# A change to a kernel

A Trainium2 kernel in Tile. Each change is traced through the code before it is run; then its result is given, and at the end why.

## The kernel

This version passes the check below. Parts that the changes do not touch are left out, as marked.

~~~python
from contextlib import ExitStack
import concourse.bass as bass
import concourse.tile as tile
from concourse import mybir
from concourse.masks import make_identity
from concourse._compat import with_exitstack
F32 = mybir.dt.float32
BF16 = mybir.dt.bfloat16
F16 = mybir.dt.float16
FP8 = mybir.dt.float8e4
I32 = mybir.dt.int32
U32 = mybir.dt.uint32
# ... lines 13 to 15 left out
PSUM = bass.MemoryType.PSUM
P = 128
# ... lines 18 to 24 left out
def kernel_body(ctx: ExitStack, tc: tile.TileContext, ins: dict, out: bass.AP):
    nc = tc.nc
    x, adj = ins["x"], ins["adj"]
    B, N, D = x.shape
    NT = N // P
    BD = B * D
    NP = B // 2
    CW = 512
    NCH = N // CW
    TPC = CW // P
    HN = ins["L3_gnn_Wh"].shape[0]
    GN = 64
    GB = 32
    NG = P // GN
    GS = 5
# ... lines 40 to 48 left out
    QS = [(s, x[0]) for s in range(GS) for x in blocks_of(s)]
# ... lines 50 to 54 left out
    const = ctx.enter_context(tc.tile_pool(name="const", bufs=1))
    ident = const.tile([P, P], F32, name="ident")
# ... lines 57 to 79 left out
    def transposed(dst, src, psp):
        pt = psp.tile([P, NP, P], F32, name="pt")
# ... lines 82 to 85 left out
    main = fast.enter_context(tc.tile_pool(name="main", bufs=1))
# ... lines 87 to 124 left out
    X = main.tile([P, NT, B, D], F32, name="X")
# ... lines 126 to 133 left out
    src = main.tile([P, NT, GS, NG], U32, name="src")
# ... lines 135 to 139 left out
    DENSE = 8
# ... lines 141 to 154 left out
    wp = l0.enter_context(tc.tile_pool(name="l0w", bufs=1, reuse_waits="tile"))
# ... lines 156 to 158 left out
    aw = adj_.enter_context(tc.tile_pool(name="adjw", bufs=1, reuse_waits="tile"))
    ap_ = adj_.enter_context(tc.tile_pool(name="adjp", bufs=2, reuse_waits="tile"))
    aps = adj_.enter_context(tc.tile_pool(name="adjps", bufs=2, space=PSUM, reuse_waits="tile"))
    def load(it):
        at = ap_.tile([P, N], I32, name="at", bufs=3)
# ... lines 164 to 207 left out
    def node_products(t0, wk, ps):
# ... lines 209 to 211 left out
        for q in range(HALF):
# ... lines 213 to 217 left out
            ph = ps.tile([P, NP, P], F32, name="ph", bufs=3)
# ... lines 219 to 233 left out
        for q, ph in enumerate(held):
# ... lines 235 to 251 left out
    nc.vector.tensor_copy(ident_h, ident)
    before = aw.tile([P, P], F32, name="before")
    nc.gpsimd.iota(before, pattern=[[1, P]], base=0, channel_multiplier=-1, allow_small_or_imprecise_dtypes=True)
# ... lines 255 to 270 left out
    for c, ends_of in enumerate(([b for _, b in WINDOWS[:-1]], [a for a, _ in WINDOWS[1:]])):
# ... lines 272 to 276 left out
    for it in range(NT):
        at = ats.pop(it) if it in ats else load(it)
        nc.scalar.dma_start(X[:, it], x[:, it * P:(it + 1) * P, :].rearrange("b p d -> p b d"))
        on = ap_.tile([P, N], BF16, name="on")
        nc.scalar.activation(on, at, AF.Sign, bias=minus_half, accum_out=deg[:, it:it + 1])
# ... lines 282 to 284 left out
        for c in range(NCH if it < DENSE else 0):
            pt = aps.tile([P, TPC, P], F32, name="pt")
            for k in range(TPC):
                j0 = (c * TPC + k) * P
                nc.tensor.matmul(pt[:, k], on[:, j0:j0 + P], ident_bf, start=True, stop=True)
            nc.scalar.activation(ET[:, c * TPC:(c + 1) * TPC, it * P:(it + 1) * P], pt, AF.Relu, saturate=False)
# ... lines 291 to 315 left out
        nc.scalar.activation(apart, node_half, AF.Abs, scale=2.0, bias=ends[:, it:it + 1])
        nc.vector.tensor_scalar(SelT[:, it], apart, deg[:, it:it + 1], None, op0=ALU.is_lt, saturate=False)
        pl = plist[:, 1:1 + GS * NG * (SL + 1)].rearrange("p (g l) -> p g l", l=SL + 1)
        ps = plist[:, CW // 2:CW // 2 + GE].rearrange("p (s n) -> p s n", n=P)
        for s in range(GS):
# ... lines 321 to 323 left out
        for k in range(GN // GB):
            of = [q for q, x in enumerate(QS) if x[1] == k]
            nc.scalar.activation(Sel[:, it, :, of[0]:of[-1] + 1].rearrange("p g q n -> p q g n"),
                                 ps.rearrange("p s (g k n) -> p s g k n", k=GN // GB, n=GB)[:, FIRST_OF[k]:LAST_OF[k] + 1, :, k],
                                 AF.Copy, saturate=False)
        at_ = ap_.tile([P, GS, NG], F32, name="at_")
        nc.vector.tensor_tensor(at_, place.unsqueeze(2).to_broadcast(at_.shape),
                                pl[:, :, SL].rearrange("p (s g) -> p s g", g=NG), ALU.subtract)
        hit = ap_.tile([P, GS * NG, SL], F32, name="hit")
# ... lines 333 to 337 left out
        nc.vector.tensor_scalar(src[:, it], at_, -1.0, float(N), op0=ALU.mult, op1=ALU.add)
# ... lines 339 to 341 left out
    wk = l0.enter_context(tc.tile_pool(name="l0k", bufs=2, reuse_waits="tile"))
    ps_e = l0.enter_context(tc.tile_pool(name="l0pse", bufs=2, space=PSUM, reuse_waits="tile"))
    ps_o = l0.enter_context(tc.tile_pool(name="l0pso", bufs=3, space=PSUM, reuse_waits="tile"))
    ps_w = l0.enter_context(tc.tile_pool(name="l0psw", bufs=1, space=PSUM, reuse_waits="tile"))
    held, zs, stats = {}, {}, {}
    def fetch(it):
        hs = wk.tile([P, GS * NG, B, D], F32, name="hs")
        for s in range(GS):
            for g in range(NG):
                gather(hs[:, s * NG + g].rearrange("p b d -> p (b d)"), htab0, it, s, g)
        selTf = wk.tile([P, GE], F32, name="selTf")
        nc.scalar.activation(selTf, SelT[:, it], AF.Copy)
        self_ = wk.tile([P, NG, NQ, GB], F32, name="self_")
        nc.scalar.activation(self_, Sel[:, it], AF.Copy)
        s1g = wk.tile([P, NG, B], F32, name="s1g")
        nc.vector.tensor_tensor(s1g, S1[:, it].unsqueeze(1).to_broadcast(s1g.shape),
                                group.unsqueeze(2).to_broadcast(s1g.shape), ALU.mult)
        pe = ps_e.tile([P, GS, NG * B], F32, name="pe")
        for s in range(GS):
            nc.tensor.matmul(pe[:, s], selTf[:, s * P:(s + 1) * P], s1g.rearrange("p g b -> p (g b)"), start=True, stop=True)
        held[it] = hs, self_, pe
    def weights(it):
        hs, self_, pe = held[it]
        wm = wk.tile([P, GS * NG, B], F32, name="wm")
        nc.vector.tensor_tensor(wm, pe.rearrange("p s (g b) -> p (s g) b", b=B), hs[:, :, :, 0], ALU.add)
        w = ps_w.tile([P, GS * NG, B], F32, name="w")
# ... lines 368 to 371 left out
    def weigh(it):
# ... lines 373 to 375 left out
        for n, ss in enumerate(TOGETHER):
            for s in ss:
                own = slice(s * NG, (s + 1) * NG)
# ... lines 379 to 389 left out
    def divide(it):
# ... lines 391 to 394 left out
        for b in range(B):
            nc.scalar.activation(z[:, b], z[:, b], AF.Copy, scale=rd[:, b:b + 1])
# ... lines 397 to 411 left out
    def normalise(it):
        rstd, nmr = stats.pop(it)
        own = slice(it % 2 * B, it % 2 * B + B)
        normed([X[:, it]], (rstd[:, own], nmr[:, own]))
    engines = {mybir.EngineType.PE, mybir.EngineType.Activation, mybir.EngineType.DVE, mybir.EngineType.Pool}
    with tc.manual_schedule(engines=engines):
        fetch(0)
        for k in range(NT + 3):
            if k + 1 < NT:
                fetch(k + 1)
            if k < NT:
                weights(k)
            if 1 <= k <= NT:
                divide(k - 1)
# ... lines 426 to 438 left out
    with ExitStack() as l1:
        wp = l1.enter_context(tc.tile_pool(name="l1w", bufs=1, reuse_waits="tile"))
        wk = l1.enter_context(tc.tile_pool(name="l1k", bufs=2, reuse_waits="tile"))
        pa = l1.enter_context(tc.tile_pool(name="l1pa", bufs=8, space=PSUM, reuse_waits="tile"))
# ... lines 443 to 456 left out
        R = wp.tile([P, NT, 3, 2, 2, HB * D], BF16, name="R")
        AT_ONCE = 4
        def make_rows(t0, pw):
            fs = []
            for t in range(t0, t0 + AT_ONCE):
                f = pw.tile([P, B, D], F32, name="f", bufs=AT_ONCE + 1)
                nc.scalar.activation(f, X[:, t], AF.Exp, scale=w0, bias=bb)
                fs.append(f)
            for f in fs:
                nc.scalar.activation(f, f, AF.Ln, bias=ones_col)
            for t, f in zip(range(t0, t0 + AT_ONCE), fs):
# ... lines 468 to 474 left out
                pieces = [R[:, t, q].rearrange("p h a n -> p (h a n)") for q in range(3)]
                nc.gpsimd.tensor_copy(pieces[0], rf)
                rest = pw.tile([P, 2 * BD], F32, name="rest")
                nc.vector.tensor_tensor(rest, rf, pieces[0], ALU.subtract)
                nc.scalar.copy(pieces[1], rest)
                nc.gpsimd.tensor_tensor(pieces[2], rest, pieces[1], ALU.subtract)
# ... lines 481 to 499 left out
        FIRST = 3
        sums = {}
        with tc.tile_pool(name="l1r", bufs=2, reuse_waits="tile") as pw:
# ... lines 503 to 509 left out
        for it in range(FIRST):
            finish(it, sums[it])
        gk = l1.enter_context(tc.tile_pool(name="l1g", bufs=8, reuse_waits="tile"))
        quads = [(it, c) for it in range(NT - 1, DENSE - 1, -1) for c in range(len(TOGETHER))]
        rss, selfs = {}, {}
        def fetch(n):
            if n < len(quads):
                it, c = quads[n]
                rss[n] = {}
                for s in TOGETHER[c]:
                    for g in range(NG):
                        rss[n][s, g] = gk.tile([P, 2, BD], F32, name="rs")
                        gather(rss[n][s, g].rearrange("p h n -> p (h n)"), rtab, it, s, g)
# ... lines 523 to 536 left out
        fetch(0)
        fetch(1)
        steps = [(it, jt) for it in range(FIRST, DENSE) for jt in range(NT)]
        LATE, EARLY = 10, 4
        n = 0
        for k, (it, jt) in enumerate(steps):
# ... lines 543 to 547 left out
            while n < len(quads) and n * (len(steps) - LATE - EARLY) <= (k - LATE) * len(quads):
                add_edges(n)
                fetch(n + 2)
                n += 1
    xtab = dram.tile([N + 1, BD], F32, name="xtab")
    ytab = dram.tile([N + 1, BD], F32, name="ytab")
    no_row(xtab)
    no_row(ytab)
    f3w = fast.enter_context(tc.tile_pool(name="f3w", bufs=1, reuse_waits="tile"))
    recs = f3w.tile([P, NT, B], F32, name="recs")
    last_recs = f3w.tile([P, HN, B], F32, name="last_recs")
    RD = 2 * HN * NP
    recT = f3w.tile([RD, P], F32, name="recT")
    few = f3w.tile([RD, NT], F32, name="few")
    early = ExitStack()
# ... lines 563 to 569 stand in the diff
    xTs = {}
    mean_row = f3w.tile([P, P], F32, name="mean_row")
    nc.vector.memset(mean_row, 1.0 / (B * P))
    shift = f3w.tile([P, 1], F32, name="shift")
    keep = f3w.tile([P, 2], F32, name="keep")
    nc.vector.memset(keep[:, 0:1], 1.0)
    nc.vector.memset(keep[:, 1:2], 0.0)
    for k in range(2):
        nc.vector.memset(keep[k * D:k * D + 1, 0:1], 0.0)
# ... lines 579 to 586 stand in the diff
    AT = hp.tile([P, HN, P], F32, name="AT")
    WoT = hp.tile([P, HN, P], F32, name="WoT")
    blocks = {}
    def load_weights(h):
        wb = hp.tile([P, P], F32, name=f"wb{h}")
        nc.gpsimd.memset(wb, 0.0)
        ob = hp.tile([P, P], F32, name=f"ob{h}")
        nc.gpsimd.memset(ob, 0.0)
        for k in range(2):
            half = slice(k * D, (k + 1) * D)
            nc.sync.dma_start(wb[half, half], ins["L3_gnn_Wh"][h])
            nc.sync.dma_start(ob[half, half], ins["L3_gnn_Wo"][:, h * D:(h + 1) * D])
        blocks[h] = wb, ob
    def prepare(h):
        wb, ob = blocks[h]
        for k in range(2):
            half = slice(k * D, (k + 1) * D)
            nc.vector.tensor_scalar(wb[half, half], wb[half, half], wb[half, k * D:k * D + 1], None, op0=ALU.subtract)
        pg = misc([P, P])
        nc.tensor.matmul(pg, wb, wb, start=True, stop=True)
        nc.vector.tensor_copy(G[:, h], pg)
        pw = misc([P, 2, P])
        nc.tensor.transpose(pw[:, 0], wb, ident)
        nc.tensor.transpose(pw[:, 1], ob, ident)
# ... lines 611 to 614 left out
    self_sc = hp.tile([P, HN], F32, name="self_sc")
    def own_scores(h):
        pu = misc([P, NP * P])
        nc.tensor.matmul(pu, G[:, h], xTs[0], start=True, stop=True)
        nc.vector.scalar_tensor_tensor(pu, pu, 1.0, xTs[0], op0=ALU.mult, op1=ALU.mult, accum_out=self_sc[:, h:h + 1])
    def set_shifts():
        pm = misc([P, HN])
        nc.tensor.matmul(pm, mean_row, self_sc, start=True, stop=True)
        nc.vector.tensor_scalar(self_sc, pm, -1.0, LEVEL, op0=ALU.mult, op1=ALU.add)
        for h in range(HN):
            for k in range(2):
                row = slice(k * D, k * D + 1)
                nc.vector.tensor_copy(G[row, h, row], self_sc[row, h:h + 1])
    with ExitStack() as l2:
        wp = l2.enter_context(tc.tile_pool(name="l2w", bufs=1, reuse_waits="tile"))
        wk = l2.enter_context(tc.tile_pool(name="l2k", bufs=2, reuse_waits="tile"))
        ps_m = l2.enter_context(tc.tile_pool(name="l2pm", bufs=2, space=PSUM, reuse_waits="tile"))
        Wsn = wp.tile([P, 2, P], F32, name="Wsn")
        nc.gpsimd.memset(Wsn, 0.0)
        for k, w in enumerate(("L2_gnn_W_self", "L2_gnn_W_neigh")):
# ... lines 635 to 651 left out
        with ExitStack() as turned:
            tk = turned.enter_context(tc.tile_pool(name="l2t", bufs=2, reuse_waits="tile"))
            ps = turned.enter_context(tc.tile_pool(name="l2ps", bufs=2, space=PSUM, reuse_waits="tile"))
            pa = turned.enter_context(tc.tile_pool(name="l2py", bufs=2, space=PSUM, reuse_waits="tile"))
            for t in turns:
                xT = tk.tile([P, NP, P], F32, name="xT")
                transposed(xT, X[:, t], ps)
                py = pa.tile([P, NP, 2, P], F32, name="py")
                for p in range(NP):
                    nc.tensor.matmul(py[:, p].rearrange("p a n -> p (a n)"), xT[:, p],
# ... lines 662 to 664 left out
                nc.scalar.copy(y, py[:, :, 1])
# ... lines 666 to 671 left out
                nc.scalar.copy(mid, rest)
                nc.gpsimd.tensor_tensor(lo, rest, mid, ALU.subtract)
                nc.vector.tensor_tensor(X[:, t], X[:, t], over(b2, [P, B, D]), ALU.add)
        gk = l2.enter_context(tc.tile_pool(name="l2g", bufs=8, reuse_waits="tile"))
        pa = l2.enter_context(tc.tile_pool(name="l2pa", bufs=4, space=PSUM, reuse_waits="tile"))
        pz = l2.enter_context(tc.tile_pool(name="l2pz", bufs=2, space=PSUM, reuse_waits="tile"))
        sums, rss, selfs, shown = {}, {}, {}, []
# ... lines 679 to 689 left out
        def scaled(to, v, stats, k, b):
            rstd, nmr = stats
            own = slice(k * B + b, k * B + b + 1)
            nc.scalar.activation(to[:, b], v[:, b], AF.Identity, scale=rstd[:, own], bias=nmr[:, own])
        def both(v, stats, k, b, on_dve):
            rstd, nmr = stats
            for i, b_ in enumerate((b, b + 1, b + B // 2, b + B // 2 + 1)):
                own = slice(k * B + b_, k * B + b_ + 1)
# ... lines 698 to 704 left out
        def chain(ts, st, left):
# ... lines 706 to 709 left out
            for k, t in enumerate(ts):
# ... lines 711 to 732 left out
            for k, t in enumerate(ts):
# ... lines 734 to 775 left out
        def fetch(n):
            if n < len(quads):
                it, c = quads[n]
                rss[n] = {}
                for s in TOGETHER[c]:
                    for g in range(NG):
                        rss[n][s, g] = gk.tile([P, BD], F32, name="rs")
                        gather(rss[n][s, g], ytab, it, s, g)
# ... lines 784 to 794 left out
        beside = {**{2 + 4 * h: (prepare, h) for h in range(HN)}, 64: (turn_nodes, 0),
                  **{72 + 8 * h: (own_scores, h) for h in range(HN)}, 104: (set_shifts,)}
        steps = [(it, jt) for it in range(DENSE) for jt in range(NT)]
        LATE, EARLY = 18, 10
        engines = {mybir.EngineType.PE, mybir.EngineType.Activation, mybir.EngineType.DVE, mybir.EngineType.Pool}
        with tc.manual_schedule(engines=engines):
            fetch(0)
            fetch(1)
# ... lines 803 to 805 left out
            for k, (it, jt) in enumerate(steps):
# ... lines 807 to 813 left out
                if k in beside:
                    f, *a = beside[k]
# ... lines 816 to 818 left out
                while n < len(quads) and n * (len(steps) - LATE - EARLY) <= (k - LATE) * len(quads):
                    add_edges(n)
                    fetch(n + 2)
                    n += 1
            while chains:
                advance()
    ptab = dram.tile([N, 3 * BD], BF16, name="ptab")
    ktab = dram.tile([N + 1, BE], F32, name="ktab")
    no_row(ktab)
    utab = dram.tile([NT, P, BD], F32, name="utab")
    dtab = dram.tile([NT, RD, P], F32, name="dtab")
    itab = dram.tile([NT, RD, P], F32, name="itab")
    bo = rows("bo", ins["L3_gnn_bo"], f3w)
# ... lines 832 to 842 stand in the diff
                nc.gpsimd.memset(hb[:, :, end:end + 1], 1.0)
        Us, os, xss, xsTs, ws, pos, h2s, zs, dTs, Rs, hTs = ({} for _ in range(11))
        def quarters(W, v, hs):
            pq = ps_s.tile([P, 2, 2, 2, P], F32, name="pscore")
            for n, h in enumerate(hs):
                for k in range(2):
                    own = slice(k * D, (k + 1) * D)
                    for j in range(2):
                        to = own if j == 0 else slice((1 - k) * D, (2 - k) * D)
                        nc.tensor.matmul(pq[to, j, n].rearrange("p a n -> p (a n)"), W[own, h, own],
                                         v(h)[own, 2 * j:2 * j + 2].rearrange("p a n -> p (a n)"), start=True, stop=True)
            return pq
        def sides(it, h0):
            pu = quarters(G, lambda h: xTs[it].rearrange("p (a n) -> p a n", n=P), (h0, h0 + 1))
            if h0 == 0:
                Us[it] = wk.tile([P, NP, HN, P], F32, name="U")
            U = Us[it].rearrange("p (j a) h n -> p j a h n", j=2)
            nc.scalar.copy(U[:, :, :, h0], pu[:, :, 0])
            nc.vector.tensor_copy(U[:, :, :, h0 + 1], pu[:, :, 1])
        TURN = (0, 2, 1, 4, 3)
        steps = [(it, g, s) for it in range(NT) for g in range(NG) for s in TURN]
        OPEN, CLOSE = (0, 2), (1, 3)
        def fetch(k):
            it, g, s = steps[k]
# ... lines 867 to 876 stand in the diff
            i0, ni = g * GN + WINDOWS[s][0], WINDOWS[s][1] - WINDOWS[s][0]
            pscore = ps_s.tile([P, 2, CW], F32, name="pscore")
            xsT = xsTs.pop(k)
            for p in range(NP):
                for k_ in range(2):
                    half = slice(k_ * D, (k_ + 1) * D)
                    f0 = p * HN * ni
                    nc.tensor.matmul(pscore[:, k_, f0:f0 + HN * ni].rearrange("p (h i) -> p h i", i=ni),
                                     xsT[half, p], Us[it][half, p, :, i0:i0 + ni], start=True, stop=True)
            w = ws[k] = wk.tile([P, 2, NP, HN, ni], F32, name="w", bufs=4)
            nc.scalar.activation(w.rearrange("p k a h i -> p k (a h i)"), pscore[:, :, 0:NP * HN * ni], AF.Exp)
            edge = Sel[:, it, g].rearrange("p q n -> p (q n)")[:, FROM[s]:FROM[s] + ni].unsqueeze(1).to_broadcast([P, NP * 2 * HN, ni])
            wt = w.rearrange("p k a h i -> p (k a h) i")
            nc.vector.scalar_tensor_tensor(wt, wt, 3.0e38, edge, op0=ALU.min, op1=ALU.mult)
        def back(k):
            it, g, s = steps[k]
            xs, w = xss.pop(k), ws.pop(k)
            for blk, a, b in blocks_of(s):
                if s == OPEN[blk]:
                    pos[it, g, blk] = ps_o.tile([P, NP, HN, GB], F32, name="po")
                po = pos[it, g, blk]
                for p in range(NP):
                    for k_ in range(2):
                        half = slice(k_ * D, (k_ + 1) * D)
                        f0 = p * P + k_ * D
                        nc.tensor.matmul(po[half, p, :, a - blk * GB:b - blk * GB], xs[:, f0:f0 + D],
                                         w[:, k_, p, :, a - WINDOWS[s][0]:b - WINDOWS[s][0]],
                                         start=(s == OPEN[blk] and p == 0), stop=(s == CLOSE[blk] and p == NP - 1))
            for blk, a, b in blocks_of(s):
                if s == CLOSE[blk]:
                    if (g, blk) == (0, 0):
                        os[it] = wk.tile([P, HN, NP, P], F32, name="o", bufs=1)
                    nc.vector.tensor_copy(os[it][:, :, :, node_block(g, blk)].rearrange("p h a i -> p a h i"), pos.pop((it, g, blk)))
            if (g, s) == (NG - 1, TURN[-1]) and it < NT - 1:
                rows_of = dtab[it].rearrange("(k n) i -> k (n i)", k=2)
                for k_ in range(2):
                    nc.sync.dma_start(rows_of[k_:k_ + 1], os[it][k_ * D:k_ * D + 1].rearrange("p h a i -> p (h a i)"))
                dTs[it] = wk.tile([2 * HN * NP, P], F32, name="dT")
                nc.sync.dma_start(dTs[it], dtab[it])
        def invert(it):
# ... lines 917 to 922 left out
            R = Rs[it] = wk.tile([P, HN, 2, 2, P], F32, name="R", bufs=1)
# ... lines 924 to 928 left out
        def last_invert(it):
            pd = ps_s.tile([P, 2, CW], F32, name="pscore")
            for h in range(HN):
                for p in range(NP):
                    for k in range(2):
                        half = slice(k * D, (k + 1) * D)
                        n = h * NP + p
                        nc.tensor.matmul(pd[:, k, n:n + 1], os[it][half, h, p], keep[half, 1:2], start=True, stop=True)
# ... lines 937 to 941 left out
        def through_w(it, h0):
# ... lines 943 to 945 left out
            nc.scalar.copy(z.rearrange(flat), pn.rearrange(flat))
            nc.vector.scalar_tensor_tensor(z.rearrange(flat), z.rearrange(flat), 0.2, z.rearrange(flat), op0=ALU.mult, op1=ALU.max)
        def divide(it, h0):
            z = zs[it, h0].rearrange("p j h a n -> p j h (a n)")
            nc.vector.tensor_tensor(z, z, Rs[it][:, h0:h0 + 2].rearrange("p h j a n -> p j h (a n)"), ALU.mult)
        def wo_all(it):
            ph = ps_s.tile([P, 2, CW], F32, name="pscore")
            for h in range(HN):
                z = zs[it, h - h % 2]
                for k in range(2):
                    own = slice(k * D, (k + 1) * D)
                    for j in range(2):
                        to = own if j == 0 else slice((1 - k) * D, (2 - k) * D)
                        nc.tensor.matmul(ph[to, j, 0:2 * P], WoT[own, h, own],
                                         z[own, j, h % 2].rearrange("p a n -> p (a n)"), start=(h == 0), stop=(h == HN - 1))
            hTs[it] = wk.tile([P, 2, 2, P], F32, name="hT", bufs=1)
            nc.scalar.copy(hTs[it].rearrange("p j a n -> p j (a n)"), ph[:, :, 0:2 * P])
            nc.sync.dma_start(utab[it], hTs[it].rearrange("p j a n -> p (j a n)"))
# ... lines 964 to 971 stand in the diff
        def with_bo(it, eng):
            hb = hbs[it % 2]
            eng.tensor_tensor(hb[:, :, 1:1 + P].rearrange("p a (k d) -> p a k d", d=D), h2s[it].rearrange("p (a k) d -> p a k d", k=2),
                              over(bo, [P, NP, 2, D]), ALU.add)
            nc.sync.dma_start(ktab[it * P:(it + 1) * P, :], hb.rearrange("p a e -> p (a e)"))
            if it == 0:
                sq = wk.tile([P, BD], F32, name="h2h", bufs=1)
                nc.scalar.activation(sq, h2s[it].rearrange("p b d -> p (b d)"), AF.Square, accum_out=shift)
        def wo_products(it, h, pool=None):
            z = zs[it, h - h % 2]
            ph = pool.tile([P, NP, P], F32, name="pscore") if pool else misc([P, NP, P])
            for p in range(NP):
                nc.tensor.matmul(ph[:, p], z[:, p // 2, h % 2, p % 2], WoT[:, h], start=True, stop=True)
            return ph
        def add_head(it, h, ph):
            dst = wk.tile([P, B, D], F32, name="h2h" if h else "h2a", bufs=1)
            nc.vector.tensor_tensor(dst, ph.rearrange("p a (k d) -> p (a k) d", k=2), along(last_recs[:, h]), ALU.mult)
            if h == 0:
                h2s[it] = dst
            elif h < HN - 1:
                nc.vector.tensor_tensor(h2s[it], h2s[it], dst, ALU.add)
            else:
                so_far = h2s[it]
                h2 = h2s[it] = wk.tile([P, B, D], F32, name="h2")
                HB = B // 2
                nc.vector.tensor_tensor(h2[:, 0:HB], so_far[:, 0:HB], dst[:, 0:HB], ALU.add)
                for k in range(2):
                    nc.vector.tensor_tensor(h2[:, HB + 1 - k::2], so_far[:, HB + k::2], dst[:, HB + k::2], ALU.add)
                with_bo(it, nc.vector)
# ... lines 1001 to 1008 stand in the diff
        def pieces(it, eng=nc.gpsimd):
            h2f = h2s[it].rearrange("p b d -> p (b d)")
            hp3 = wk.tile([P, 3, BD], BF16, name="hp3")
            rest = wk.tile([P, BD], F32, name="rest", bufs=1)
            nc.scalar.copy(hp3[:, 0], h2f)
            nc.vector.tensor_tensor(rest, h2f, hp3[:, 0], ALU.subtract)
            nc.scalar.copy(hp3[:, 1], rest)
            eng.tensor_tensor(hp3[:, 2], rest, hp3[:, 1], ALU.subtract)
            nc.sync.dma_start(ptab[it * P:(it + 1) * P, :], hp3.rearrange("p k n -> p (k n)"))
            eng.tensor_tensor(X[:, it], X[:, it], over(b3, [P, B, D]), ALU.add)
        nodes_of = {}
        U2 = [f3w.tile([P, NP, 2, P], F32, name=f"U2_{k}") for k in range(2)]
        bar = f3w.tile([P, NG, GN // GB, B, GB], BF16, name="bar")
        def make_bar():
# ... lines 1023 to 1025 left out
            nc.vector.tensor_tensor(not_own, ident[:, 0:GN], ident[:, GN:P], ALU.add)
            nc.vector.tensor_scalar(not_own, not_own, -1.0, -NEG, op0=ALU.add, op1=ALU.mult)
            nc.vector.memset(bar, 0.0)
            for g in range(NG):
                own = slice(g * GN, (g + 1) * GN)
                for k in range(GN // GB):
                    nc.vector.tensor_copy(bar[own, g, k], not_own[own, k * GB:(k + 1) * GB].unsqueeze(1).to_broadcast([GN, B, GB]))
        def node_side(it, pool, **kw):
            hi = pool.tile([P, 3, BD], BF16, name="hi")
            nc.sync.dma_start(hi.rearrange("p k n -> p (k n)"), ptab[it * P:(it + 1) * P, :])
            for k in range(2):
                half = slice(k * D, (k + 1) * D)
                nc.sync.dma_start(U2[it % 2][half, :, k], utab[it, half, :].rearrange("p (a n) -> p a n", n=P))
            selTb = pool.tile([P, 2, P], BF16, name="selTb")
            nc.scalar.activation(selTb.rearrange("p s n -> p (s n)"), SelT[:, it, MID * P:(MID + 2) * P], AF.Copy)
            self_ = pool.tile([P, NG, 2, GB], F32, name="self_", **kw)
# ... lines 1042 to 1080 stand in the diff
            through_w(t, 0)
            through_w(t, 2)
            last_invert(t)
            turn_back(t - 1)
            ph = wo_products(t, 0)
            add_head(t, 0, ph)
            for h in range(1, HN):
                add_head(t, h, wo_products(t, h, ps_s))
            turn_last(t)
            pieces(t - 1, nc.vector)
            pieces(t, nc.vector)
    with ExitStack() as fifth:
        fp = fifth.enter_context(tc.tile_pool(name="f5w", bufs=1, reuse_waits="tile"))
        gk = fifth.enter_context(tc.tile_pool(name="f5g", bufs=9, reuse_waits="tile"))
        fk = fifth.enter_context(tc.tile_pool(name="f5k", bufs=2, reuse_waits="tile"))
        ps_t = fifth.enter_context(tc.tile_pool(name="f5pst", bufs=2, space=PSUM, reuse_waits="tile"))
        ps_s = fifth.enter_context(tc.tile_pool(name="f5pss", bufs=2, space=PSUM, reuse_waits="tile"))
        ps_e = fifth.enter_context(tc.tile_pool(name="f5pse", bufs=1, space=PSUM, reuse_waits="tile"))
        ps_o = fifth.enter_context(tc.tile_pool(name="f5pso", bufs=1, space=PSUM, reuse_waits="tile"))
        g3 = rows("g3", ins["L3_gnn_gamma"], fp)
        for it in range(2):
# ... lines 1102 to 1107 left out
        hss, hsTs, pes, ws, wxs, zs, stats, sums = ({} for _ in range(8))
        def fetch(u):
            it, s = units[u]
            hs = hss[u] = gk.tile([P, NG, B, E], F32, name="hs")
            for g in range(NG):
                gather(hs[:, g].rearrange("p b e -> p (b e)"), ktab, it, s, g)
        def pairs(v):
            return v.rearrange("p g (a k) e -> p g a (k e)", k=2)[:, :, :, 1:1 + P]
        def turn(u):
            it, s = units[u]
            hs = hss[u]
            if s in BY_ROWS:
                hi, _, selTb = nodes_of[it]
                pe = pes[u] = ps_e.tile([P, NG, B, D], F32, name="pe")
                for q in range(3):
                    for g in range(NG):
                        nodes = slice(g * GN, (g + 1) * GN)
                        nc.tensor.matmul(pe[:, g].rearrange("p b d -> p (b d)"), selTb[nodes, s - MID],
                                         hi[nodes, q], start=(q == 0), stop=(q == 2))
                return
            hsT = hsTs[u] = fk.tile([P, NG, NP, P], F32, name="hsT", bufs=3)
            for g in range(NG):
                pt = ps_t.tile([P, NP, P], F32, name="pt")
                for p in range(NP):
                    nc.tensor.transpose(pt[:, p], pairs(hs)[:, g, p], ident)
                nc.scalar.copy(hsT[:, g], pt)
        def score(u):
            it, s = units[u]
            if s in BY_ROWS:
                hs = hss[u]
                pr = fk.tile([P, NG, B, D], F32, name="pr", bufs=1)
                sc = fk.tile([P, NG * B], F32, name="sc")
                nc.vector.tensor_tensor(pr.rearrange("p g (a k) d -> p g a (k d)", k=2),
                                        pes.pop(u).rearrange("p g (a k) d -> p g a (k d)", k=2), pairs(hs), ALU.mult)
                nc.vector.tensor_reduce(sc, pr.rearrange("p k b d -> p (k b) d"), AX.X, ALU.add)
                ws[u] = fk.tile([P, NG * B], F32, name="w_mid")
                nc.scalar.activation(ws[u], sc, AF.Exp, bias=shift)
                return
            k = blocks_of(s)[0][0]
            hsT = hsTs.pop(u)
            U = U2[it % 2]
            pscore = ps_s.tile([P, NG, B, GB], F32, name="ps2")
            for g in range(NG):
                nc.tensor.matmul(pscore[:, g].rearrange("p b i -> p (b i)"), SelT[:, it, s * P:(s + 1) * P],
                                 bar[:, g, k].rearrange("p b i -> p (b i)"), start=True, stop=False)
                for p in range(NP):
                    nc.tensor.matmul(pscore[:, g, 2 * p:2 * p + 2], hsT[:, g, p], U[:, p, :, node_block(g, k)],
                                     start=False, stop=(p == NP - 1))
            ws[u] = fk.tile([P, NG, B, GB], F32, name="w2", bufs=3)
            nc.scalar.activation(ws[u].rearrange("p g b i -> p (g b i)"), pscore.rearrange("p g b i -> p (g b i)"), AF.Exp, bias=shift)
# ... lines 1158 to 1171 left out
        def back(u):
            it, s = units[u]
            if s == ORDER[0]:
                sums[it] = ps_o.tile([P, 2, CW], F32, name="po")
            po = sums[it][:, :, 0:B // 2 * E].rearrange("p j (b e) -> p j b e", e=E)
            hs, w = hss.pop(u), ws.pop(u)
            if s == MID:
                self_, wx = nodes_of[it][1], wxs.pop(u)
                for k in range(GN // GB):
                    first, last = s == BEGIN[k], s == END[k]
                    for j in range(2):
                        for g in range(NG):
                            nc.tensor.matmul(po[node_block(g, k), j].rearrange("p b e -> p (b e)"), self_[:, g, k],
                                             wx[:, g, j * B // 2:(j + 1) * B // 2].rearrange("p b e -> p (b e)"), start=first, stop=last)
                return
            k = blocks_of(s)[0][0]
            for t in range(B):
                j, b = divmod(t, B // 2)
                for g in range(NG):
                    nc.tensor.matmul(po[node_block(g, k), j, b], w[:, g, t], hs[:, g, t], start=(s == BEGIN[k] and b == 0),
                                     stop=(s == END[k] and b == B // 2 - 1))
        def divide(it):
# ... lines 1194 to 1214 left out
        def solve(t0):
            n = 2 if t0 < PAIRED else 1
            of = triples.pop(t0).rearrange("p n a (k m) -> p (n a k) m", m=3)
            var, rstd, tmp, nmr = (small.tile([P, n * B], F32, name=f"ln_{k}{n}") for k in "vrtm")
            nc.vector.scalar_tensor_tensor(var, of[:, :, 2], 1.0 / D, eps.to_broadcast(var.shape), op0=ALU.mult, op1=ALU.add)
            inv_sqrt(rstd, var, tmp)
            nc.vector.scalar_tensor_tensor(nmr, of[:, :, 1], -1.0, rstd, op0=ALU.mult, op1=ALU.mult)
            stats[t0] = rstd, nmr
        def normalise(it, b0=0, b1=B):
            t0 = it - it % 2 if it < PAIRED else it
            rstd, nmr = stats[t0]
            for b in range(b0, b1):
# ... lines 1227 to 1230 left out
                else:
                    nc.scalar.activation(v, v, AF.Identity, scale=r, bias=n)
# ... lines 1233 to 1250 left out
        def look():
# ... lines 1252 to 1262 left out
            pc = ps_t.tile([P, NT], F32, name="pt")
# ... lines 1264 to 1271 left out
        FIRST, TURNED, SCORED = range(3)
        regular = {
            FIRST: {6: [(divide, 0)], 11: [(divide, 1)], 17: [(with_gamma, 0), (with_x, 0)], 19: [(with_gamma, 1)]},
            TURNED: {14: [(normalise, 0, 0, H)], 16: [(normalise, 0, H), (normalise, 1, 0, H)], 18: [(normalise, 1, H)],
# ... lines 1276 to 1279 left out
        last_pair = {
            FIRST: {6: [(divide, 0)], 11: [(divide, 1)], 14: [(with_gamma, 0), (with_x, 0)], 15: [(with_gamma, 1)]},
            TURNED: {13: [(normalise, 0)], 14: [(normalise, 1)], 17: [(normalise, 0), (store, 0)], 18: [(normalise, 1), (store, 1)]},
# ... lines 1283 to 1285 left out
        alone = {
            FIRST: {6: [(divide, 0)]},
            TURNED: {},
# ... lines 1289 to 1292 left out
        def beside(when, u):
            for plan, t in plans:
                for f, n, *a in plan[when].get(u - t * PER, ()):
                    f(t + n, *a)
        PER = GS
        AHEAD = 5
        last = len(units) - 1
        with tc.manual_schedule(engines=engines):
            for u in range(AHEAD):
                fetch(u)
            turn(0)
            turn(1)
            score(0)
            for u in range(len(units) + 6):
                beside(FIRST, u)
                if u + AHEAD <= last:
                    fetch(u + AHEAD)
                if u + 2 <= last:
                    turn(u + 2)
                beside(TURNED, u)
                if u <= last:
                    weigh(u)
                if u + 1 <= last:
                    score(u + 1)
                beside(SCORED, u)
                if 1 <= u <= last + 1:
                    back(u - 1)
                if u == 2 * PER:
                    look()
                if u % PER == 1 and 1 < u // PER + 1 < NT:
                    nodes_of[u // PER + 1] = node_side(u // PER + 1, fk, bufs=2)
        many_recs(0, recs)
        pb = ps_t.tile([1, 10], F32, name="pt")
# ... lines 1326 to 1331 left out
    with tc.If(bad > 0), ExitStack() as anyway:
        main = anyway.enter_context(tc.tile_pool(name="gmain", bufs=1))
        small = anyway.enter_context(tc.tile_pool(name="gsmall", bufs=2))
        neg_id_bf = main.tile([P, P], BF16, name="neg_id_bf")
        nc.vector.tensor_scalar_mul(neg_id_bf, ident, NEG)
        minus_id = main.tile([P, P], F32, name="minus_id")
        nc.vector.tensor_scalar_mul(minus_id, ident, -1.0)
# ... lines 1339 to 1342 left out
        X = main.tile([P, NT, B, D], F32, name="X")
# ... lines 1344 to 1347 left out
        MT = main.tile([P, NT, N], FP8, name="MT")
# ... lines 1349 to 1353 left out
        with tc.tile_pool(name="adjp", bufs=3) as ap_, tc.tile_pool(name="adjps", bufs=4, space=PSUM) as aps:
            for it in range(NT):
                at = ap_.tile([P, N], I32, name="at")
# ... lines 1357 to 1360 left out
                for c in range(NCH):
                    pt = aps.tile([P, TPC, P], F32, name="pt")
                    for k in range(TPC):
                        j0 = (c * TPC + k) * P
                        nc.tensor.matmul(pt[:, k], off[:, j0:j0 + P], ident_bf, start=True, stop=True)
                    dst = MT[:, c * TPC:(c + 1) * TPC, it * P:(it + 1) * P]
                    if c % 2:
                        nc.scalar.activation(dst, pt, AF.Copy, saturate=False)
                    else:
                        nc.vector.tensor_copy(dst, pt, saturate=False)
                own = ap_.tile([P, P], F32, name="own")
                nc.vector.tensor_tensor(own, at[:, it * P:(it + 1) * P], ident, ALU.add)
# ... lines 1373 to 1379 left out
            for c in range(NCH):
                pr = aps.tile([1, TPC, P], F32, name="pt")
                for k in range(TPC):
                    it = c * TPC + k
                    nc.tensor.matmul(pr[:, k], lone[:, it:it + 1], ident, start=True, stop=True)
                nc.vector.tensor_copy(lone_row[:, c * CW:(c + 1) * CW], pr.rearrange("p k n -> p (k n)"))
        def layer_norm(chunks, pool, gamma=None, beta=None):
# ... lines 1387 to 1389 left out
            for c, v in enumerate(chunks):
# ... lines 1391 to 1402 left out
            for c, v in enumerate(chunks):
# ... lines 1404 to 1407 left out
        with ExitStack() as l0:
# ... lines 1409 to 1411 left out
            ps = l0.enter_context(tc.tile_pool(name="l0ps", bufs=4, space=PSUM))
# ... lines 1413 to 1426 left out
            for t in range(NT):
# ... lines 1428 to 1432 left out
                ph = ps.tile([P, NP, P], F32, name="pt")
# ... lines 1434 to 1446 left out
            pm8 = ps.tile([B, P], F32, name="pt")
# ... lines 1448 to 1450 left out
            pmb = ps.tile([P, B], F32, name="pt")
# ... lines 1452 to 1464 left out
            pc = ps.tile([1, NP, 2, D], F32, name="pt")
# ... lines 1466 to 1471 left out
            for b in range(B):
# ... lines 1473 to 1475 left out
                    pf = ps.tile([P, TPC, P], F32, name="pt")
# ... lines 1477 to 1500 left out
                if k == 1:
                    for c in range(NCH):
                        pt = ps.tile([P, TPC, P], F32, name="pt")
# ... lines 1504 to 1519 left out
        with ExitStack() as l1:
            wp = l1.enter_context(tc.tile_pool(name="l1w", bufs=1))
            wk = l1.enter_context(tc.tile_pool(name="l1k", bufs=2))
            ps = l1.enter_context(tc.tile_pool(name="l1ps", bufs=3, space=PSUM))
# ... lines 1524 to 1530 left out
            R = wp.tile([P, NT, 2, 2, HB * D], F32, name="R")
# ... lines 1532 to 1550 left out
            for h in range(2):
# ... lines 1552 to 1554 left out
                for q in range(HB * D // P):
                    pm = ps.tile([P, P], F32, name="pm")
# ... lines 1557 to 1559 left out
                    pb = ps.tile([P, P], F32, name="pm")
# ... lines 1561 to 1585 left out
        with ExitStack() as l2:
            wp = l2.enter_context(tc.tile_pool(name="l2w", bufs=1))
            wk = l2.enter_context(tc.tile_pool(name="l2k", bufs=2))
            ps = l2.enter_context(tc.tile_pool(name="l2ps", bufs=2, space=PSUM))
# ... lines 1590 to 1601 left out
            for t in range(NT):
                xT = wk.tile([P, NP, P], F32, name="xT")
# ... lines 1604 to 1628 left out
        with ExitStack() as l3:
# ... lines 1630 to 1633 left out
            ps_s = l3.enter_context(tc.tile_pool(name="l3pss", bufs=3, space=PSUM))
            ps_o = l3.enter_context(tc.tile_pool(name="l3pso", bufs=2, space=PSUM))
            ps_m = l3.enter_context(tc.tile_pool(name="l3psm", bufs=1, space=PSUM))
            def misc(shape):
                return ps_m.tile(shape, F32, name="pm")
            M = wp.tile([P, NT, N], FP8, name="M")
# ... lines 1640 to 1643 left out
            for it in range(NT):
                for c in range(NCH):
                    pd = ps_s.tile([P, TPC, P], F32, name="pscore")
                    for q in range(TPC):
                        nc.tensor.matmul(pd[:, q], MT[:, c * TPC + q, it * P:(it + 1) * P], ident_bf, start=True, stop=True)
                    dst = M[:, it, c * CW:(c + 1) * CW]
# ... lines 1650 to 1669 left out
            bias = wp.tile([D, HN + 1], F32, name="bias")
# ... lines 1671 to 1677 left out
            sides = []
# ... lines 1679 to 1685 left out
            def prepare(u, b, h):
                hs, hm = sides[u % 2]
                if h == 0 and b % 2 == 0:
                    xT = wp.tile([P, N], F32, name="xT")
                    for c in range(NCH):
                        px = misc([P, TPC, P])
# ... lines 1692 to 1696 left out
                hp, hk = divmod(min(h, HN - 1), 2)
                k = b % 2
                for t in range(0, NT, 8):
                    ph = misc([P, 8, D])
# ... lines 1701 to 1703 left out
                            nc.tensor.matmul(ph[:, q], state["xT"][k * D:(k + 1) * D, ts],
                                             WhT[k * D:(k + 1) * D, h * D:(h + 1) * D], start=True, stop=True)
# ... lines 1706 to 1735 left out
            def attend(u, b, h):
                hs, hm = sides[u % 2]
                hp, hk = divmod(min(h, HN - 1), 2)
                if h == HN:
                    state["O"] = wp.tile([P, NT, D], F32, name="O")
                for c in range(NCH):
                    cs = slice(c * CW, (c + 1) * CW)
                    po = ps_o.tile([P, CW], F32, name="po")
                    for jt in range(NT):
                        pscore = ps_s.tile([P, CW], F32, name="pscore")
# ... lines 1746 to 1755 left out
                    if h < HN:
                        ph = misc([D, CW])
# ... lines 1758 to 1799 left out
    shape = inputs["x"].shape
# ... lines 1801 to 1805 left out
~~~

## The check

Each version is built for the chip and then run in the instruction-level simulator with its race detector on. The run must end, and the outputs must be finite and agree with the reference within bounds. A version can fail by a data race, a semaphore race, a deadlock, NaN or inf, wrong values, a read of memory that it has not written, or a refusal by the build. The simulator fills memory that was never written with NaN and refuses most reads of bytes that still belong to an earlier tile. Tile gives a tile its slot at its first write; tiles of one tag take their slots in the order in which the code first writes them, while other ready work may be reordered; a deadlock over slots is found when the kernel is built. The race detector takes semaphore waits and drains, with what follows from them, as order. Queue order serves between TensorE's matmuls and transposes, except in the row-tile case below; on another engine it does not order a compute instruction's write after an earlier compute instruction's read, whatever the distance. It also counts as data races, when nothing orders them, two engines on one PSUM bank and 32-partition quadrant, reads included; two matmuls from different row tiles of one tiling mode into one bank and quadrant; and two Pool instructions in which different Q7 cores both read or both write the same 16 partitions, the cores being counted from each operand's start partition. A wait on an engine's compute instruction covers its earlier compute instructions. Most reads of SBUF or PSUM bytes last written under another tensor's name are refused, padding included.

## Change 1, to the kernel above

~~~diff
--- before.py
+++ after.py
@@ -563,7 +563,15 @@
     hp = early.enter_context(tc.tile_pool(name="f3h", bufs=1, reuse_waits="tile"))
     ps_m = None
     def misc(shape):
-        return ps_m.tile(shape, F32, name="pm")
+        return ps_m.tile(shape, F32, name="pt" if halves else "pm")
+    halves = False
+    def turn_over(dst, src):
+        for p in range(NP):
+            if not halves:
+                nc.tensor.transpose(dst[:, p], src(p), ident)
+            for k in range(2 if halves else 0):
+                half = slice(k * D, (k + 1) * D)
+                nc.tensor.transpose(dst[:, p, half], src(p)[half], ident[half, half])
     ones_x = [hp.tile([P, B, D], F32, name=f"Xo{k}") for k in range(3)]
     for Xo in ones_x:
         nc.gpsimd.memset(Xo[:, :, 0:1], 1.0)
@@ -579,8 +587,7 @@
         nc.vector.memset(keep[k * D:k * D + 1, 1:2], 1.0)
     def turn_nodes(it):
         px = misc([P, NP, P])
-        for p in range(NP):
-            nc.tensor.transpose(px[:, p], X[:, it, 2 * p:2 * p + 2, :].rearrange("p b d -> p (b d)"), ident)
+        turn_over(px, lambda p: X[:, it, 2 * p:2 * p + 2, :].rearrange("p b d -> p (b d)"))
         xTs[it] = hp.tile([P, NP * P], F32, name="xT", bufs=2)
         nc.scalar.activation(xTs[it], px.rearrange("p a n -> p (a n)"), AF.Identity, scale=keep[:, 0:1], bias=keep[:, 1:2])
     G = hp.tile([P, HN, P], F32, name="G")
@@ -832,11 +839,11 @@
     b3 = rows("b3", ins["L3_gnn_beta"], f3w)
     with early, ExitStack() as heads:
         wk = heads.enter_context(tc.tile_pool(name="f3s", bufs=2, reuse_waits="tile"))
-        gk = heads.enter_context(tc.tile_pool(name="f3g", bufs=11, reuse_waits="tile"))
-        ps_t = heads.enter_context(tc.tile_pool(name="f3pst", bufs=1, space=PSUM, reuse_waits="tile"))
+        gk = heads.enter_context(tc.tile_pool(name="f3g", bufs=10, reuse_waits="tile"))
+        ps_t = heads.enter_context(tc.tile_pool(name="f3pst", bufs=2, space=PSUM, reuse_waits="tile"))
         ps_s = heads.enter_context(tc.tile_pool(name="f3pss", bufs=2, space=PSUM, reuse_waits="tile"))
         ps_o = heads.enter_context(tc.tile_pool(name="f3pso", bufs=2, space=PSUM, reuse_waits="tile"))
-        ps_m = heads.enter_context(tc.tile_pool(name="f3psm", bufs=1, space=PSUM, reuse_waits="tile"))
+        ps_m, halves = ps_t, True
         hbs = [wk.tile([P, NP, 2 * E], F32, name=f"hb{k}", bufs=1) for k in range(2)]
         for hb in hbs:
             for end in (0, 2 * E - 1):
@@ -867,10 +874,9 @@
             xss[k] = gk.tile([P, BD], F32, name="xs")
             gather(xss[k], xtab, it, s, g)
         def turn(k):
-            pt = ps_t.tile([P, NP, P], F32, name="pt")
-            for p in range(NP):
-                nc.tensor.transpose(pt[:, p], xss[k][:, p * P:(p + 1) * P], ident)
-            xsTs[k] = wk.tile([P, NP, P], F32, name="xsT", bufs=3)
+            pt = misc([P, NP, P])
+            turn_over(pt, lambda p: xss[k][:, p * P:(p + 1) * P])
+            xsTs[k] = wk.tile([P, NP, P], F32, name="xsT", bufs=4)
             nc.scalar.copy(xsTs[k], pt)
         def score(k):
             it, g, s = steps[k]
@@ -964,8 +970,7 @@
         def turn_back(it):
             hT = hTs.pop(it)
             ph = misc([P, NP, P])
-            for p in range(NP):
-                nc.tensor.transpose(ph[:, p], hT[:, p // 2, p % 2], ident)
+            turn_over(ph, lambda p: hT[:, p // 2, p % 2])
             h2s[it] = wk.tile([P, B, D], F32, name="h2")
             nc.scalar.copy(h2s[it].rearrange("p b d -> p (b d)"), ph.rearrange("p a n -> p (a n)"))
             with_bo(it, nc.gpsimd)
@@ -1001,8 +1006,7 @@
         def turn_last(it):
                 h2 = h2s[it]
                 ph = misc([P, NP, P])
-                for p in range(NP):
-                    nc.tensor.transpose(ph[:, p], h2[:, 2 * p:2 * p + 2].rearrange("p b d -> p (b d)"), ident)
+                turn_over(ph, lambda p: h2[:, 2 * p:2 * p + 2].rearrange("p b d -> p (b d)"))
                 hTs[it] = wk.tile([P, 2, 2, P], F32, name="hT", bufs=1)
                 nc.scalar.copy(hTs[it].rearrange("p j a n -> p (j a n)"), ph.rearrange("p a n -> p (a n)"))
                 nc.sync.dma_start(utab[it], hTs[it].rearrange("p j a n -> p (j a n)"))
@@ -1042,39 +1046,45 @@
             q = QS.index((MID, 0))
             nc.scalar.activation(self_, Sel[:, it, :, q:q + 2], AF.Copy)
             return hi, self_, selTb
-        beside = {
-            0: [(wo_all, -2)], 1: [(sides, 1, 0)], 2: [(through_w, -1, 0)], 3: [(invert, -1)], 4: [(through_w, -1, 2)],
-            5: [(turn_back, -2)], 6: [(sides, 1, 2)], 7: [(pieces, -2), (turn_nodes, 2)], 8: [(divide, -1, 0)], 9: [(divide, -1, 2)],
-        }
-        PER = NG * GS
+        QUARTERS = [(through_w, -1, 0), (through_w, -1, 2), (sides, 1, 0), (sides, 1, 2), (wo_all, -1)]
+        TURNED = {0: (turn_back, -2), 2: (turn_nodes, 2)}
+        beside = {1: [(pieces, -2), (invert, -1)], 3: [(divide, -1, 0), (divide, -1, 2)]}
+        PER = NG * GS // 2
         engines = {mybir.EngineType.PE, mybir.EngineType.Activation, mybir.EngineType.DVE, mybir.EngineType.Pool}
-        AHEAD = 7
+        AHEAD = 8
         with tc.manual_schedule(engines=engines):
+            def call(of, f, t, *a):
+                if 0 <= of + t < (NT if t > 0 else NT - 1):
+                    f(of + t, *a)
             for h in range(0, HN, 2):
                 sides(0, h)
             turn_nodes(1)
             for k in range(AHEAD):
                 fetch(k)
-            turn(0)
-            turn(1)
-            score(0)
-            for k in range(len(steps) + 1):
-                if k + AHEAD < len(steps):
-                    fetch(k + AHEAD)
-                if k + 2 < len(steps):
-                    turn(k + 2)
-                it, j = divmod(k, PER)
-                for f, t, *a in beside.get(j, ()):
-                    if 0 <= it + t < (NT if t > 0 else NT - 1):
-                        f(it + t, *a)
-                if k + 1 < len(steps):
-                    score(k + 1)
-                if k:
-                    back(k - 1)
-                if k == 3:
+            for k in range(2):
+                turn(k)
+            for m in range(len(steps) // 2):
+                it, j = divmod(m, PER)
+                two = (2 * m, 2 * m + 1)
+                for k in two:
+                    if k + AHEAD < len(steps):
+                        fetch(k + AHEAD)
+                for k in two:
+                    if k + 2 < len(steps):
+                        turn(k + 2)
+                for k in two:
+                    score(k)
+                if j in TURNED:
+                    call(it, *TURNED[j])
+                call(it, *QUARTERS[j])
+                for of in beside.get(j, ()):
+                    call(it, *of)
+                for k in two:
+                    back(k)
+                if m == 1:
                     make_bar()
-                if k == 2 * PER + 7:
-                    pm = misc([P, 1])
+                if m == 2 * PER + 3:
+                    pm = misc([P, NP, P])[:, 0, 0:1]
                     nc.tensor.matmul(pm, mean_row, shift, start=True, stop=True)
                     nc.vector.tensor_scalar(shift, pm, -1.0, LEVEL, op0=ALU.mult, op1=ALU.add)
             t = NT - 1
~~~

### Trace

1. Hunks in order.
- Line 566: `misc` names its tile "pt" when `halves`, else "pm". New flag `halves = False` and new helper `turn_over(dst, src)`, which emits either one full transpose per p or two half transposes per p.
- Line 582: `turn_nodes` calls `turn_over` into `px`.
- Line 839: `f3g` goes from 11 to 10 bufs, `f3pst` from 1 to 2, and `f3psm` goes. `ps_m, halves = ps_t, True`.
- Line 874: `turn` takes `misc([P, NP, P])` and `turn_over`; `xsT` goes from 3 to 4 bufs.
- Lines 970 and 1006: `turn_back` and `turn_last` call `turn_over`.
- Line 1046: the schedule works on pairs of steps, with PER = 5, AHEAD = 8, `QUARTERS`, `TURNED` and a new `beside`. The mean product uses `misc([P, NP, P])[:, 0, 0:1]`.

2. Sizes. `half = slice(k * D, (k + 1) * D)` for k in 0 and 1 covers P = 128 rows, as in `wb[half, half]` on a [P, P] tile, so D = 64. B is not printed as a number. One bank-wide tile `pscore[:, g]` of B·GB columns, the tables and `pt` [P, NP, P] all fit B = 8, so NP = 4 and `pt` is 4·128·4 = 2048 bytes, one bank. Whatever B is, one p of `pt` spans 512 bytes, a quarter of a bank.

3. Are the names bound when they are read? `misc` and `turn_over` close over `ps_m` and `halves` of `kernel_body`. Under `l2`, `ps_m` is `l2pm` and `halves` is False, so `turn_nodes(0)` issues the old full transposes and `prepare` and `own_scores` keep tag "pm". After `ps_m, halves = ps_t, True` each call gets tag "pt" of `f3pst`. This closes at the assignment.

4. PSUM space in the heads. `f3pst` 2 banks; `f3pss` 2 tiles of [P, 2, CW], 4 banks; `f3pso` 2 tiles [P, NP, HN, GB], with HN = 4 (NP·HN·32·4 bytes = 2048), 2 banks. The total is 8, as it was with 1 + 4 + 2 + 1. SBUF: one `xs` of BD·4 = 2048 bytes goes and one `xsT` of NP·P·4 = 2048 bytes comes. The sum is unchanged, so the build has space.

5. Are the new transposes legal operands? For k = 0, `src(p)[half]` is partitions 0 to 63 with 128 columns, and `ident[half, half]` is [64, 64] on partitions 0 to 63; the output `dst[:, p, half]` is [128, 64], all partitions, columns 0 to 63. For k = 1 both inputs start at partition 64, and the output is columns 64 to 127 of the same 128. Start partitions 0 and 64 are allowed row positions, the dtypes are fp32 throughout, and the identity's diagonal block is an identity. The values would be right: column j of the result is row j of the source.

6. What do the two outputs share? The first call in the heads is `turn_nodes(1)` with p = 0. k = 0 contracts rows 0 to 63 of the array, row tile 0, and writes partitions 0 to 127, bytes 0 to 255 of the bank. k = 1 contracts rows 64 to 127, row tile 64, and writes partitions 0 to 127, bytes 256 to 511 of the same bank. Both use the 64-row, 128-column mode. All four quadrants of the one bank are written by both. The columns are disjoint.

7. Does anything order them? Both are TensorE instructions in succession with no read of `px` between them. Their only common tile is `px`, and no engine that could signal a wait stands between. Queue order is the only order. The Trainium skill's PSUM page says that different row tiles cannot access one PSUM bank at the same time and that software must synchronise them; it reports the collision error or wrong sums for two writes from different row tiles into one bank and quadrant. The check repeats this: queue order serves between TensorE's matmuls and transposes, "except in the row-tile case below". Disjoint columns do not help, since the rule goes by bank and quadrant. Tile's tracker gives two TensorE instructions queue order only.

8. Could a transpose fall outside that rule? The skill's TensorE page calls a transpose a MATMUL with `transpose_mode` on, so it is a matmul with a row tile like any other. The contrast in the surrounding code is plain: `score` uses `pscore[:, k_, ...]` and puts k_ = 0 and 1 in separate 2 KiB banks; `quarters` uses `pq[to, j, n]`, where k = 0 and k = 1 meet in bank j only on different 64-partition halves; `last_invert` uses `pd[:, k, ...]`. In each, two row tiles never share bank and quadrant. `dst[:, p, half]` does share.

9. How often? `turn(0)`, `turn(1)` and every later `turn(k)` do the same with p = 0 to 3 and k alternating 0, 1, so eight writes alternate row tiles in one bank. `turn_back` and `turn_last` repeat it. The k = 1 of one p and the k = 0 of the next p also alternate.

10. Remaining places: gather slots. At trip m, fetches reach 2m + 9 while steps 2m to 2m + 9 are live, ten tiles, and 2m − 1 was released by `back` in trip m − 1. First trip: 8 and 9 join 0 to 7, ten slots. The last trips fetch nothing, by `k + AHEAD < len(steps)`. It fits `bufs=10`. `xsT`: `turn(2m + 2)` and `turn(2m + 3)` precede `score(2m)`, so four are live, which is `bufs=4`.

11. The side work. In tile it, j = 0 runs `turn_back(it - 2)`, whose `hTs` came from `wo_all(it - 2)` at j = 4 of it − 1, before the next `hT` of `bufs=1`. `through_w` at j = 0 and 1, `invert` at j = 1, `divide` at j = 3 and `wo_all` at j = 4 follow data order; `dTs[it - 1]` came from the last `back` of tile it − 1. `turn_nodes(it + 2)` at j = 2 takes the slot of `xTs[it]`, last read by `sides(it, 2)` in tile it − 1. Then `sides(it + 1, …)` at j = 2 and 3 reads the surviving one, and U is complete before `score` of it + 1.

12. The shift. m = 2·5 + 3 = 13 is tile 2, j = 3; `with_bo(0)` writes `shift` at j = 0 of tile 2, so it is written before the product reads it. The bodies of `invert` and `through_w` are partly left out and nothing rests on them.

13. Weighing. Names, space, slots and order of the side work hold, so the build should not refuse it and no slot cycle shows. The half transposes of `turn_over` put row tiles 0 and 64 into one bank and the same quadrants with only queue order between them, on every schedule, first in `turn_nodes(1)`. The forecast is a data race reported by the race detector, a PSUM conflict between the two transposes of one p.

Verdict before the run: it fails with a data race (chance of passing: 5 in 100).

### Result

The version failed with a data race.

~~~text
PsumBankConflict: PSUM bank conflict (core 0): PE WRITE(pt_8035) and the earlier PE WRITE(pt_8035) both use PSUM bank 0, partitions 0-31, and nothing orders them: the earlier instruction is PE instruction #4006 and engine PE is only synchronized with PE instructions through #3989. PSUM collision: two Tensor Engine matmuls from different row tiles (stationary operands at SBUF partitions 0 and 64, tiling mode 64x128) write the same PSUM bank quadrant (partitions 0-127 and 0-127) without ordering. The PE array runs different row tiles of one tiling mode concurrently; on trn2 this is NRT error 1004 (PSUM_COLLISION) at 4 or more fp32 columns per matmul and silently wrong sums at 1-2 columns.
Prior Instruction I-8036 :  PE Matmult out=[dt.float32@pt_8035_set:[[512, 128], [1, 64]]] in=[dt.float32@ident_58_set:[[128, 64], [1, 64]], dt.float32@X_80_set+512:[[8192, 64], [1, 128]]] start_tensor_calc=True stop_tensor_calc=True is_transpose=True tile_size=(64, 128) tile_position=(0, 0) 
Current Instruction I-8037 :  PE Matmult out=[dt.float32@pt_8035_set+64:[[512, 128], [1, 64]]] in=[dt.float32@ident_58_set+8256:[[128, 64], [1, 64]], dt.float32@X_80_set+524800:[[8192, 64], [1, 128]]] start_tensor_calc=True stop_tensor_calc=True is_transpose=True tile_size=(64, 128) tile_position=(64, 0) 
~~~

## Trying a fix

Step 6 found this: I-8036 and I-8037 are k = 0 and k = 1 of `turn_over` on `X`, positions (0, 0) and (64, 0), both in bank 0 of pt_8035. Each k needs its own bank; the other three callers share the slip.

~~~diff
--- before.py
+++ after.py
@@ -566,11 +566,16 @@
         return ps_m.tile(shape, F32, name="pt" if halves else "pm")
     halves = False
-    def turn_over(dst, src):
+    def turn_over(src):
+        if not halves:
+            pt = misc([P, NP, P])
+            for p in range(NP):
+                nc.tensor.transpose(pt[:, p], src(p), ident)
+            return pt.rearrange("p a (k d) -> p a k d", k=2)
+        pt = misc([P, 2, CW])
         for p in range(NP):
-            if not halves:
-                nc.tensor.transpose(dst[:, p], src(p), ident)
-            for k in range(2 if halves else 0):
+            for k in range(2):
                 half = slice(k * D, (k + 1) * D)
-                nc.tensor.transpose(dst[:, p, half], src(p)[half], ident[half, half])
+                nc.tensor.transpose(pt[:, k, p * D:(p + 1) * D], src(p)[half], ident[half, half])
+        return pt[:, :, 0:NP * D].rearrange("p k (a d) -> p a k d", d=D)
     ones_x = [hp.tile([P, B, D], F32, name=f"Xo{k}") for k in range(3)]
     for Xo in ones_x:
@@ -587,8 +592,7 @@
         nc.vector.memset(keep[k * D:k * D + 1, 1:2], 1.0)
     def turn_nodes(it):
-        px = misc([P, NP, P])
-        turn_over(px, lambda p: X[:, it, 2 * p:2 * p + 2, :].rearrange("p b d -> p (b d)"))
+        px = turn_over(lambda p: X[:, it, 2 * p:2 * p + 2, :].rearrange("p b d -> p (b d)"))
         xTs[it] = hp.tile([P, NP * P], F32, name="xT", bufs=2)
-        nc.scalar.activation(xTs[it], px.rearrange("p a n -> p (a n)"), AF.Identity, scale=keep[:, 0:1], bias=keep[:, 1:2])
+        nc.scalar.activation(xTs[it].rearrange("p (a k d) -> p a k d", k=2, d=D), px, AF.Identity, scale=keep[:, 0:1], bias=keep[:, 1:2])
     G = hp.tile([P, HN, P], F32, name="G")
     AT = hp.tile([P, HN, P], F32, name="AT")
@@ -841,5 +845,5 @@
         wk = heads.enter_context(tc.tile_pool(name="f3s", bufs=2, reuse_waits="tile"))
         gk = heads.enter_context(tc.tile_pool(name="f3g", bufs=10, reuse_waits="tile"))
-        ps_t = heads.enter_context(tc.tile_pool(name="f3pst", bufs=2, space=PSUM, reuse_waits="tile"))
+        ps_t = heads.enter_context(tc.tile_pool(name="f3pst", bufs=1, space=PSUM, reuse_waits="tile"))
         ps_s = heads.enter_context(tc.tile_pool(name="f3pss", bufs=2, space=PSUM, reuse_waits="tile"))
         ps_o = heads.enter_context(tc.tile_pool(name="f3pso", bufs=2, space=PSUM, reuse_waits="tile"))
@@ -875,8 +879,7 @@
             gather(xss[k], xtab, it, s, g)
         def turn(k):
-            pt = misc([P, NP, P])
-            turn_over(pt, lambda p: xss[k][:, p * P:(p + 1) * P])
+            pt = turn_over(lambda p: xss[k][:, p * P:(p + 1) * P])
             xsTs[k] = wk.tile([P, NP, P], F32, name="xsT", bufs=4)
-            nc.scalar.copy(xsTs[k], pt)
+            nc.scalar.copy(xsTs[k].rearrange("p a (k d) -> p a k d", k=2), pt)
         def score(k):
             it, g, s = steps[k]
@@ -970,8 +973,7 @@
         def turn_back(it):
             hT = hTs.pop(it)
-            ph = misc([P, NP, P])
-            turn_over(ph, lambda p: hT[:, p // 2, p % 2])
+            ph = turn_over(lambda p: hT[:, p // 2, p % 2])
             h2s[it] = wk.tile([P, B, D], F32, name="h2")
-            nc.scalar.copy(h2s[it].rearrange("p b d -> p (b d)"), ph.rearrange("p a n -> p (a n)"))
+            nc.scalar.copy(h2s[it].rearrange("p (a k) d -> p a k d", k=2), ph)
             with_bo(it, nc.gpsimd)
         def with_bo(it, eng):
@@ -1006,8 +1008,7 @@
         def turn_last(it):
                 h2 = h2s[it]
-                ph = misc([P, NP, P])
-                turn_over(ph, lambda p: h2[:, 2 * p:2 * p + 2].rearrange("p b d -> p (b d)"))
+                ph = turn_over(lambda p: h2[:, 2 * p:2 * p + 2].rearrange("p b d -> p (b d)"))
                 hTs[it] = wk.tile([P, 2, 2, P], F32, name="hT", bufs=1)
-                nc.scalar.copy(hTs[it].rearrange("p j a n -> p (j a n)"), ph.rearrange("p a n -> p (a n)"))
+                nc.scalar.copy(hTs[it].rearrange("p j a (k d) -> p (j a) k d", k=2), ph)
                 nc.sync.dma_start(utab[it], hTs[it].rearrange("p j a n -> p (j a n)"))
         def pieces(it, eng=nc.gpsimd):
~~~

Each half now has its own 2 KiB bank of a [P, 2, CW] tile, so row tiles 0 and 64 never share a bank in `turn_over`. One such slot keeps `f3pst` at 2 banks and the heads at 2 + 4 + 2 = 8. Each tile is copied out before the next needs the slot, so no cycle shows. The copies gather columns by view. A fault in the new schedule, hidden so far, is the main risk; a pass is likely. Chance of passing: 85 in 100.

The patched version passed the check.

The pass confirms that a bank for each half clears the conflict; the patched version was not run on a chip.

The patch cures the fault: both row tiles stay, with no added wait between them. `f3pst` gives up the second slot that the change gave it, so consecutive `pt` tiles share one. A half-transpose tile fills 1024 of each bank's 2048 bytes. The passing run took in all four callers of `turn_over`; the message names the conflict for `turn_nodes` alone, and for the other three it is read from the code.

## Why change 1 failed

The rule is in the message and in the Trainium skill's PSUM page: different row tiles of one tiling mode may not write one bank and quadrant at once, whatever the columns. The lines before the change were protected by one full transpose per p with the whole `ident`, which is a single row tile.

A chip would be harmed too: the skill page reports measured error 1004 at 4 or more columns, and each write here has 64. This kernel on a chip: not run.

The trace in hindsight. Steps 6 and 7 decided it, and both hold on the deciding point.

Step 2 is false in "One bank-wide tile `pscore[:, g]` of B·GB columns": 8·32 fp32 are 1024 bytes, half a bank; the whole [P, NG, B, GB] tile is the bank. Its guess of B = 8 is borne out by the message: 512 elements per partition of `pt` give NP = 4. Step 7's "Their only common tile is `px`" holds only for writes: the message shows both instructions also reading `X` and `ident`, on different partitions, and two reads order nothing.

The result settles step 8's doubt: a transpose counts as a matmul here. The patched version kept the paired schedule and passed, which agrees with steps 10 to 12 on its slots and order. Step 12's "nothing rests on them" is too strong: step 11's data order takes for granted what the partly left-out bodies of `invert` and `through_w` read and write.

To carry over. When TensorE instructions, such as the two halves of a split transpose, become different row tiles of one tiling mode, check that they write different PSUM banks or different quadrants, or that a wait or an explicit drain orders them; queue order and disjoint columns of one bank are not enough.
